# A change to a kernel

A Trainium2 kernel in raw Bass. Each change is traced through the code before it is run; then its result is given, and at the end why.

## The inputs

From the reference program:

~~~python
kernel_name = 'mk_vit_tower_d1_tok_img512_r4_1a7c7f'
~~~

The reference program's inputs, by name, type and shape:

~~~text
x: float32 [32, 1, 128, 128]
L0_tok_W1_w: float32 [128, 256]
L0_tok_W1_b: float32 [128]
L0_tok_W1_sw: float32 [128, 256]
L0_tok_W1_sb: float32 [128]
L0_tok_W2_w: float32 [128, 256]
L0_tok_W2_b: float32 [128]
L0_tok_W2_sw: float32 [128, 256]
L0_tok_W2_sb: float32 [128]
L0_tok_W3_w: float32 [128, 128]
L0_tok_W3_b: float32 [128]
L0_tok_eps_in1: float32 [256]
L0_tok_eps_out1: float32 [128]
L0_tok_eps_in2: float32 [256]
L0_tok_eps_out2: float32 [128]
L0_attn_kernel: float32 [24, 128, 64]
L0_attn_head_kernel: float32 [512, 128]
L0_ffn_ln_g: float32 [128]
L0_ffn_ln_b: float32 [128]
L0_ffn_w_r: float32 [8, 128]
L0_ffn_b_r: float32 [8]
L0_ffn_W1: float32 [8, 128, 512]
L0_ffn_b1: float32 [8, 512]
L0_ffn_W2: float32 [8, 512, 128]
L0_ffn_b2: float32 [8, 128]
~~~

## The kernel

This version passes the check below. Parts that the changes do not touch are left out, as marked.

~~~python
from contextlib import ExitStack
import concourse.bass as bass
from concourse import mybir
F32 = mybir.dt.float32
BF16 = mybir.dt.bfloat16
I32 = mybir.dt.int32
U32 = mybir.dt.uint32
ALU = mybir.AluOpType
ACT = mybir.ActivationFunctionType
AX_X = mybir.AxisListType.X
P = 128
IMAGES, SIDE, PATCH = 32, 128, 16
L = (SIDE // PATCH) ** 2
D = 128
PIX = PATCH * PATCH
NTOK = IMAGES * L
HEADS, HD = 8, 64
PAIRS = HEADS // 2
EXPERTS, HID = 8, 512
FC = HID // P
GROUP = 256
GROUPS = NTOK // GROUP
TILES = GROUP // P
IPG = GROUP // L
IPT = P // L
BANK = 512
EPS = 1e-5
ROWLEN = D + 1
EXPERT_TILE = 256
TAIL = 2 * GROUP + EXPERT_TILE
REGION = NTOK + TAIL
IDLE_ROWS = EXPERTS * REGION
TAIL_ROWS = EXPERTS * TAIL
C_IDENT = 0
C_UPPER = C_IDENT + P
C_POS = C_UPPER + P
C_IOTA = C_POS + D
C_EBASE = C_IOTA + TILES * EXPERTS
C_DEST = C_EBASE + TILES * EXPERTS
C_STEP = C_DEST + 2 * TILES
C_FULL = C_STEP + EXPERTS
C_BASE = C_FULL + EXPERTS
C_LOWER = C_BASE + EXPERTS
C_TAIL = C_LOWER + EXPERTS * EXPERTS
TAIL_R = TAIL // P
C_END = C_TAIL + EXPERTS * TAIL_R
T_W = 0
T_SW = T_W + 2 * 2 * P
T_EI = T_SW + 2 * 2 * P
T_VEC = T_EI + 4
T_W3 = T_VEC + 6
T_ROUTER = T_W3 + P
T_B1 = T_ROUTER + EXPERTS
T_END = T_B1 + EXPERTS * FC
R_EO = 0
R_B3 = R_EO + 2 * P
R_G = R_B3 + D
R_B = R_G + D
R_BR = R_B + D
R_B2 = R_BR + EXPERTS
R_END = R_B2 + EXPERTS * D
def constants():
# ... lines 63 to 73 left out
    c[:, C_IOTA:C_EBASE] = np.tile(np.arange(EXPERTS), TILES)
    c[:, C_EBASE:C_DEST] = np.tile(np.arange(EXPERTS) * REGION, TILES)
# ... lines 76 to 86 left out
def vit_tower(nc, patches, small, rows, attn, E_W1, E_W2, consts, out):
    rows_dram = nc.dram_tensor("expert_rows", [IDLE_ROWS + EXPERTS * EXPERT_TILE, ROWLEN], F32, kind="Internal").ap()
    mixed_dram = nc.dram_tensor("chosen_rows", [2 * NTOK + TAIL_ROWS, D], F32, kind="Internal").ap()
    ctx = ExitStack()
    with ctx:
        def sb(name, shape, dt=F32):
            return ctx.enter_context(nc.sbuf_tensor(name, shape, dt))
        def sem(name):
            return ctx.enter_context(nc.semaphore(name))
# ... lines 96 to 189 left out
        cnt = sb("cnt", [P, 2, EXPERTS])
        over = sb("over", [P, EXPERTS, EXPERTS])
        steps = sb("steps", [P, 2, EXPERTS])
        before = sb("before", [P, EXPERTS, EXPERTS])
# ... lines 194 to 196 left out
        work = [sb(f"work{n}", [P, 3, EXPERTS], I32) for n in range(2)]
        fill = sb("fill", [P, EXPERTS], I32)
        ring = sb("ring", [P, 2, 2, ROWLEN])
        xe = [sb(f"xe{h}", [P, ROWLEN]) for h in range(2)]
        xeT = sb("xeT", [P, EXPERT_TILE])
        hid = sb("hid", [P, FC, EXPERT_TILE])
        idx_next = sb("idx_next", [P, 2], U32)
        idx_now = [sb(f"idx_now{h}", [P, 1], U32) for h in range(2)]
# ... lines 205 to 207 left out
        ps = ctx.enter_context(nc.psum_tensor("ps", [P, 8, BANK], F32))
        S_BANK, V_BANK, PT_BANK, O_BANK, Z_BANK, N_BANK = 0, 2, 3, 4, 5, 7
        VALUES_BANKS = (V_BANK, O_BANK)
        ROUTER_BANK, ROWS_BANK = PT_BANK, S_BANK + 1
        HID_BANKS = (0, 1, 5, 6)
        names = """cst_in small_in rows_in attn_in x_in0 x_in1 x_in2 ew_in noise_a noise_step w_noise
            bias_ready posb bf_ready run0 tail_ready qkT_p qkTs
            embed_p gpre_ready up_ready clip_ready exp_ready num_ready den_ready log_ready rec_ready fac_step
            gu_ready gnu_ready mT_ready w3_p ln1_step ln1_ln ln1_guess xn_ready xnT_p xnT_ready
            z_p z_out s_p v_p vs_ready soft_max soft_sub soft_sum soft_rec e_ready prob_ready pt_p probT_ready pv_p
            o_ready wo_p h1_ready hh_ready hy_ready ln2_step ln2_ln ln2_guess send_step send_ready hft_p hfT_ready
            lg_p route_step gate_exp gate_step rank_p slot_ready scattered
            full_p full_step rest_p rest_step work_ready tail_out idle_out fill_p fill_step xe_in ring_free xe_ready xet_p xeT_ready hid_p
            hid_ready y_p ye_ready idx_step idx_ready0 idx_ready1 y_out0 y_out1 fin_in0 fin_in1 fin_in2 fin_in3 mix_step out_done passed""".split()
        s = {n: sem(n) for n in names}
        def wait(eng, name, g, per=1, k=0):
            if isinstance(g, int) and g < 0:
                return
            eng.wait_ge(s[name], g * per + k + 1)
        LN1, LN2, ROUTE = 9, 11, 16
        def entry(eng, n, what, lo, hi):
            return eng.value_load(work[n // EXPERTS][0:1, what, n % EXPERTS:n % EXPERTS + 1], min_val=lo, max_val=hi)
        def end_of(eng, n):
            if n % EXPERTS == 0:
                eng.wait_ge(s["work_ready"], n // EXPERTS + 1)
            return entry(eng, n, 0, 1, 6 * EXPERTS)
        def expert_steps(eng, step, between):
            first, end = 0, end_of(eng, 0)
            for n in range(2 * EXPERTS):
                after = []
                def load(n=n, after=after):
                    if n + 1 < 2 * EXPERTS:
                        after.append(end_of(eng, n + 1))
                with eng.Fori(first, end) as j:
                    step(n % EXPERTS, j, load)
                between(n)
                first, end = end, (after or [None])[0]
        def apart(eng):
            eng.sem_inc(s["passed"])
        def g_is_last(g):
            return isinstance(g, int) and g == GROUPS - 1
        FIRST_STEP, LOOP_FROM, LOOP_TO, LAST_STEP = -3, 2, GROUPS - 3, GROUPS - 1
        def rows_at(g):
            return N_BANK if g_is_last(g) else ROWS_BANK
        def router_at(g, col, width):
            bank, base = (N_BANK, GROUP) if g_is_last(g) else (ROUTER_BANK, 0)
            return ps[:, bank, base + col:base + col + width]
        def has(g):
            return not isinstance(g, int) or 0 <= g < GROUPS
        def all_steps(eng, step):
            for g in range(FIRST_STEP, LOOP_FROM):
                step(g)
            with eng.Fori(LOOP_FROM, LOOP_TO) as g:
                step(g)
            for g in range(LOOP_TO, LAST_STEP + 1):
                step(g)
        def h_at(g):
            return h_all[:, g, :, :] if isinstance(g, int) else \
                h_all[:].rearrange("p g i d -> p (g i) d")[:, bass.ds(g * TILES, TILES), :]
        def h_tile(g, i):
            return h_all[:, g, i, :] if isinstance(g, int) else \
                h_all[:].rearrange("p g i d -> p (g i d)")[:, bass.ds(g * (TILES * D) + i * D, D)]
        def ring_at(j):
            return ring[:].rearrange("p j h c -> p (j h) c")[:, bass.ds((j % 2) * 2, 2), :]
        def z_src(q):
            return ps[:, Z_BANK + (q + 1) % 2, :].rearrange("p (h b t) -> p h b t", h=2, b=IPG)
        def z_dst(q):
            return zs[:, :, 2 * q:2 * q + 2, :].rearrange("p b h t -> p h b t")
        block = ctx.enter_context(nc.Block())
        @block.sync
        def _(sp):
            sp.dma_start(sm[:], small).then_inc(s["small_in"], 16)
            sp.dma_start(row[:], rows.partition_broadcast(P)).then_inc(s["rows_in"], 16)
            sp.dma_start(at[:].rearrange("p a b c -> p (a b c)"), attn).then_inc(s["attn_in"], 16)
            sp.wait_ge(s["x_in2"], 16)
            sp.dma_start(ew1[:].rearrange("p e f -> p (e f)"), E_W1).then_inc(s["ew_in"], 16)
            sp.dma_start(ew2[:].rearrange("p e c d -> p (e c d)"), E_W2).then_inc(s["ew_in"], 16)
            sp.wait_ge(s["tail_ready"], 2)
            sp.dma_start(rows_dram[IDLE_ROWS:IDLE_ROWS + EXPERT_TILE, :].rearrange("(p r) c -> p r c", p=P),
                         tail[:, 0, 0:EXPERT_TILE // P, :]).then_inc(s["idle_out"], 16)
            sp.wait_ge(s["fill_step"], 1)
            for e in range(EXPERTS):
                n = sp.value_load(fill[0:1, e:e + 1], min_val=0, max_val=NTOK)
                dst = rows_dram[bass.ds(n + e * REGION, TAIL), :]
                sp.dma_start(dst.rearrange("(p r) c -> p r c", r=TAIL_R), tail[:, e, :, :])\
                    .then_inc(s["tail_out"], 16)
            def load_step(j, at_row):
                sp.wait_ge(s["ring_free"], j + 1)
                apart(sp)
                sp.dma_start(ring_at(j), rows_dram[bass.ds(at_row, EXPERT_TILE), :].rearrange("(h p) c -> p h c", p=P))\
                    .then_inc(s["xe_in"], 16)
                sp.wait_ge(s["xe_in"], (j + 1) * 16)
                apart(sp)
            total = 0
            sp.wait_ge(s["idle_out"], 16)
            sp.wait_ge(s["work_ready"], 1)
            for n in range(2 * EXPERTS):
                if n % EXPERTS == 0:
                    sp.wait_ge(s["scattered"], 16 * (GROUPS - 1 + n // EXPERTS) * 2 * TILES)
                if n == EXPERTS:
                    sp.wait_ge(s["work_ready"], 2)
                first_row = entry(sp, n, 2, 0, IDLE_ROWS)
                c = entry(sp, n, 1, 1, EXPERTS)
                with sp.Fori(0, c) as i:
                    load_step(i + total, i * EXPERT_TILE + first_row)
                total = entry(sp, n, 0, 1, 6 * EXPERTS)
            load_step(total, 0)
            load_step(total + 1, 0)
            for h in range(2):
                sp.wait_ge(s[f"y_out{h}"], (total + 1) * 16)
            ncol = 4
            mv_ = mixed_dram[0:2 * NTOK, :].rearrange("(k t p) d -> k p t d", k=2, p=P)
            for q in range(NTOK // P // ncol):
                cols = slice(ncol * q, ncol * q + ncol)
                sp.dma_start(first[:, cols, :], mv_[0][:, cols, :]).then_inc(s[f"fin_in{q}"], 16)
                sp.dma_start(second[:, cols, :], mv_[1][:, cols, :]).then_inc(s[f"fin_in{q}"], 16)
            ov = out.rearrange("a l d -> (a l) d").rearrange("(t p) d -> p t d", p=P)
            for q in range(NTOK // P // ncol):
                cols = slice(ncol * q, ncol * q + ncol)
                sp.wait_ge(s["mix_step"], 8 * (q + 1))
                sp.dma_start(ov[:, cols, :], first[:, cols, :]).then_inc(s["out_done"], 16)
            sp.wait_ge(s["out_done"], 16 * (NTOK // P // ncol))
        @block.gpsimd
        def _(pool):
# ... lines 332 to 341 left out
            def probabilities(g, i):
                wait(pool, "e_ready", g, TILES, i)
                wait(pool, "soft_rec", g, TILES, i)
                wait(pool, "pt_p", g - 1, TILES, i)
                pool.tensor_tensor(prob[:, i, :, :], sx[:, i, :, :],
                                   srec[:, i, :].unsqueeze(2).broadcast_to([P, HEADS, L]), ALU.mult)\
                    .then_inc(s["prob_ready"], 1)
            def rows_to_send(g):
                wait(pool, "hh_ready", g, TILES, 1)
                pool.tensor_tensor(hg[:], hh[:], g_row.unsqueeze(1).broadcast_to([P, TILES, D]), ALU.mult)\
                    .then_inc(s["send_step"], 1)
                if not (isinstance(g, int) and g == 0):
                    pool.wait_ge(s["scattered"], g * (32 * TILES))
                wait(pool, "hft_p", g - 1)
                pool.wait_ge(s["send_step"], g * 4 + 1)
                apart(pool)
                for k in range(2):
                    pool.tensor_copy(send[k][:, :, D], dest[:, k, :]).then_inc(s["send_step"], 1)
                pool.wait_ge(s["send_step"], g * 4 + 2)
                pool.tensor_tensor(send[0][:, :, 0:D], hg[:], b_row.unsqueeze(1).broadcast_to([P, TILES, D]),
                                   ALU.add).then_inc(s["send_ready"], 1)
                pool.wait_ge(s["send_step"], g * 4 + 4)
                apart(pool)
                pool.tensor_scalar(dest[:], dest[:], float(GROUP), None, ALU.add).then_inc(s["send_step"], 1)
            def scatter(g):
                wait(pool, "slot_ready", g)
                wait(pool, "send_ready", g, 2, 1)
                pool.wait_ge(s["send_step"], g * 4 + 5)
                apart(pool)
                if isinstance(g, int) and g == GROUPS - 2:
                    pool.wait_ge(s["tail_out"], 16 * EXPERTS)
                for n in range(2 * TILES):
                    scatter_tile(n)
            def scatter_tile(n):
                k, i = n // TILES, n % TILES
                pool.indirect_dma_start(rows_dram, bass.IndirectOffsetOnAxis(ap=slot[:, n:n + 1], axis=0),
                                        send[k][:, i, :], None).then_inc(s["scattered"], 16)
            def gate_times_up(g):
                wait(pool, "up_ready", g)
                wait(pool, "gnu_ready", g - 1)
                pool.tensor_tensor(gu[:], gpre[:], up[:], ALU.mult).then_inc(s["gu_ready"], 1)
            def times_numerator(g):
                wait(pool, "num_ready", g)
                wait(pool, "gu_ready", g)
                pool.tensor_tensor(gnu[:], gnum[:], gu[:], ALU.mult).then_inc(s["gnu_ready"], 1)
            def step(g):
                if has(g):
                    probabilities(g, 0)
                if has(g + 3):
                    gate_times_up(g + 3)
                if has(g):
                    probabilities(g, 1)
                if has(g - 1):
                    rows_to_send(g - 1)
                if has(g + 3):
                    times_numerator(g + 3)
                if has(g - 1):
                    scatter(g - 1)
            all_steps(pool, step)
            rows_to_send(GROUPS - 1)
            pool.wait_ge(s["tail_ready"], 2)
            for h in range(2):
                pool.dma_start(mixed_dram[2 * NTOK + h * P:2 * NTOK + (h + 1) * P, :], tail[:, 0, 0, 0:D])\
                    .then_inc(s[f"y_out{h}"], 16)
            def results(e, j, load_end):
                for h in range(2):
                    pool.wait_ge(s["ye_ready"], j * 2 + h + 3)
                    apart(pool)
                    pool.indirect_dma_start(
                        mixed_dram, bass.IndirectOffsetOnAxis(ap=idx_now[h][:, 0:1], axis=0),
                        ye[h][:], None).then_inc(s[f"y_out{h}"], 16)
                load_end()
            def last_rows(n):
                if n == 2:
                    wait(pool, "slot_ready", GROUPS - 1)
                    wait(pool, "send_ready", GROUPS - 1, 2, 1)
                if 2 <= n < 2 + 2 * TILES:
                    scatter_tile(n - 2)
            expert_steps(pool, results, last_rows)
        @block.scalar
        def _(act):
            act.dma_start(cst[:], consts).then_inc(s["cst_in"], 16)
            for n, (a, b) in enumerate(((0, GROUP), (GROUP, 4 * GROUP), (4 * GROUP, NTOK))):
                act.dma_start(xT[:, :, a:b], patches[:, :, a:b]).then_inc(s[f"x_in{n}"], 16)
            act.preload_act_table(ACT.Sqrt)
            act.wait_ge(s["small_in"], 16)
            ei_in = sm[:, T_EI:T_VEC]
# ... lines 429 to 447 left out
            def linears_out(g):
                wait(act, "embed_p", g)
                wait(act, "gu_ready", g - 1)
                act.activation(gpre[:], ps[:, Z_BANK, 0:GROUP], ACT.Identity, bias=bias_tok[:, 0:1])\
                    .then_inc(s["gpre_ready"], 1)
                act.activation(up[:], ps[:, Z_BANK, GROUP:2 * GROUP], ACT.Identity, bias=bias_tok[:, 1:2])\
                    .then_inc(s["up_ready"], 1)
            def gate_exp(g):
                wait(act, "clip_ready", g)
                act.activation(gexp[:], gclip[:], ACT.Exp).then_inc(s["exp_ready"], 1)
            def gate_guess(g):
                wait(act, "den_ready", g)
                act.activation(glog[:], gden[:], ACT.Ln).then_inc(s["log_ready"], 1)
                wait(act, "log_ready", g)
                act.activation(grec[:], glog[:], ACT.Exp, scale=-1.0).then_inc(s["rec_ready"], 1)
            def norm1(g):
                wait(act, "ln1_step", g, LN1, 5)
                act.activation(ln1[:], ve1[:], ACT.Ln).then_inc(s["ln1_ln"], 1)
                wait(act, "ln1_ln", g)
                act.activation(r1[:], ln1[:], ACT.Exp, scale=-0.5).then_inc(s["ln1_guess"], 1)
            def norm1_out(g):
                wait(act, "xnT_p", g)
                wait(act, "v_p", g - 1, TILES, 1)
                act.activation(xnT[:], ps[:, N_BANK, GROUP:2 * GROUP], ACT.Copy).then_inc(s["xnT_ready"], 1)
            def z_out(g, q):
                wait(act, "z_p", g, 4, q)
                act.activation(z_dst(q), z_src(q), ACT.Copy).then_inc(s["z_out"], 1)
            def values(g, i):
                wait(act, "v_p", g, TILES, i)
                wait(act, "pv_p", g - 1, TILES, i)
                act.activation(vs[:, i].rearrange("p b a k -> p (b a k)"), ps[:, VALUES_BANKS[i], :], ACT.Copy)\
                    .then_inc(s["vs_ready"], 1)
            def expo(g, i):
                wait(act, "soft_sub", g, TILES, i)
                act.activation(sx[:, i].rearrange("p h t -> p (h t)"), sx[:, i].rearrange("p h t -> p (h t)"),
                               ACT.Exp).then_inc(s["e_ready"], 1)
            def probs_out(g, i):
                wait(act, "pt_p", g, TILES, i)
                wait(act, "pv_p", g - 1, TILES, i)
                act.activation(probT[:, i].rearrange("p a b -> p (a b)"), ps[:, PT_BANK, :], ACT.Copy)\
                    .then_inc(s["probT_ready"], 1)
            def o_out(g, i):
                wait(act, "pv_p", g, TILES, i)
                wait(act, "wo_p", g - 1)
                act.activation(oT[:, i].rearrange("p a b -> p (a b)"), ps[:, O_BANK, :], ACT.Copy)\
                    .then_inc(s["o_ready"], 1)
            def norm2(g):
                wait(act, "ln2_step", g, LN2, 5)
                act.activation(ln2[:], ve2[:], ACT.Ln).then_inc(s["ln2_ln"], 1)
                wait(act, "ln2_ln", g)
                act.activation(r2[:], ln2[:], ACT.Exp, scale=-0.5).then_inc(s["ln2_guess"], 1)
            def norm2_out(g):
                wait(act, "ln2_step", g, LN2, 10)
                wait(act, "send_step", g - 1, 4, 1)
                apart(act)
                for i in range(TILES):
                    act.activation(hh[:, i, :], h_tile(g, i), ACT.Identity, scale=rstd2[:, 1, i:i + 1],
                                   bias=shift2[:, 1, i:i + 1]).then_inc(s["hh_ready"], 1)
            def add_norm2(g):
                wait(act, "hh_ready", g, TILES, 1)
                apart(act)
                for i in range(TILES):
                    act.activation(h_tile(g, i), h_tile(g, i), ACT.Identity, scale=grow2[:, i:i + 1],
                                   bias=shift2[:, 0, i:i + 1]).then_inc(s["hy_ready"], 1)
            def send_copy(g):
                wait(act, "send_ready", g, 2, 0)
                act.activation(send[1][:, :, 0:D], send[0][:, :, 0:D], ACT.Copy).then_inc(s["send_ready"], 1)
            def hfT_out(g):
                wait(act, "hft_p", g)
                act.activation(hfT[:].rearrange("p i t -> p (i t)"), ps[:, rows_at(g), 0:GROUP], ACT.Copy)\
                    .then_inc(s["hfT_ready"], 1)
            def step(g):
                if has(g):
                    expo(g, 0)
# ... lines 522 to 553 left out
                    z_out(g + 1, 3)
                if has(g - 1):
                    hfT_out(g - 1)
                    add_norm2(g - 1)
                if has(g):
                    o_out(g, 1)
            act.wait_ge(s["bias_ready"], 1)
            all_steps(act, step)
            norm2(GROUPS - 1)
            norm2_out(GROUPS - 1)
            add_norm2(GROUPS - 1)
            act.preload_act_table(ACT.Gelu)
            def hidden(e, j, load_end):
                for f in range(FC):
                    act.wait_ge(s["hid_p"], j * FC + f + 1)
                    act.activation(hid[:, f, :], ps[:, HID_BANKS[f], 0:EXPERT_TILE], ACT.Gelu,
                                   bias=sm[:, T_B1 + e * FC + f:T_B1 + e * FC + f + 1])\
                        .then_inc(s["hid_ready"], 1)
                load_end()
            def last_rows(n):
                if n == 0:
                    send_copy(GROUPS - 1)
                    hfT_out(GROUPS - 1)
            expert_steps(act, hidden, last_rows)
            wait(act, "route_step", GROUPS - 1, ROUTE, 3)
            act.activation(ediff[:], diff[:], ACT.Exp).then_inc(s["gate_exp"], 1)
        @block.vector
        def _(dve):
            dve.wait_ge(s["cst_in"], 16)
            dve.tensor_copy(upper[:], cst[:, C_UPPER:C_UPPER + P]).then_inc(s["bf_ready"], 1)
            dve.wait_ge(s["noise_a"], 6)
# ... lines 585 to 604 left out
            def newton(name, g, per, k, ve, r, n, to):
                dve.scalar_tensor_tensor(n, r, -0.5, r, ALU.mult, ALU.mult).then_inc(s[name], 1)
                wait(dve, name, g, per, k)
                dve.tensor_tensor(n, n, ve, ALU.mult).then_inc(s[name], 1)
                wait(dve, name, g, per, k + 1)
                dve.scalar_tensor_tensor(to, n, 1.5, r, ALU.add, ALU.mult).then_inc(s[name], 1)
                wait(dve, name, g, per, k + 2)
            def gate_clip(g):
                wait(dve, "gpre_ready", g)
                dve.tensor_scalar(gclip[:], gpre[:], 20.0, None, ALU.min).then_inc(s["clip_ready"], 1)
            def gate_fraction(g):
                wait(dve, "exp_ready", g)
                dve.scalar_tensor_tensor(gnum[:], gexp[:], 2.0, gexp[:], ALU.add, ALU.mult).then_inc(s["num_ready"], 1)
                wait(dve, "num_ready", g)
                dve.tensor_scalar(gden[:], gnum[:], 2.0, None, ALU.add).then_inc(s["den_ready"], 1)
            def gated(g):
                wait(dve, "rec_ready", g)
                dve.scalar_tensor_tensor(gleft[:], gden[:], -1.0, grec[:], ALU.mult, ALU.mult)\
                    .then_inc(s["fac_step"], 1)
                wait(dve, "fac_step", g, 2, 0)
                dve.scalar_tensor_tensor(gfac[:], gleft[:], 2.0, grec[:], ALU.add, ALU.mult)\
                    .then_inc(s["fac_step"], 1)
                wait(dve, "fac_step", g, 2, 1)
                wait(dve, "gnu_ready", g)
                wait(dve, "w3_p", g - 1)
                dve.tensor_tensor(mT[:], gfac[:], gnu[:], ALU.mult).then_inc(s["mT_ready"], 1)
            def token_norm(g):
# ... lines 632 to 645 left out
                wait(dve, "ln1_step", g, LN1, 4)
                dve.tensor_scalar(ve1[:], mv1[:, :, 1], EPS, None, ALU.add).then_inc(s["ln1_step"], 1)
            def token_norm_out(g):
                wait(dve, "ln1_guess", g)
                newton("ln1_step", g, LN1, 6, ve1[:], r1[:], n1[:], rstd1[:])
                wait(dve, "xnT_p", g - 1)
                for i in range(TILES):
                    ins = dve.tensor_scalar(xn[:, i, :], h_tile(g, i), mv1[:, i, 0:1], rstd1[:, i:i + 1],
                                            ALU.subtract, ALU.mult)
                    ins.then_inc(s["xn_ready"], 1)
# ... lines 656 to 663 left out
            def soft_b(g, i):
                wait(dve, "e_ready", g, TILES, i)
                dve.tensor_reduce(ssum[:, i, :], sx[:, i], AX_X, ALU.add).then_inc(s["soft_sum"], 1)
                wait(dve, "soft_sum", g, TILES, i)
                dve.reciprocal(srec[:, i, :], ssum[:, i, :]).then_inc(s["soft_rec"], 1)
            def residual(g):
                wait(dve, "wo_p", g)
                h = h_at(g)
                dve.tensor_tensor(h, ps[:, V_BANK, 0:GROUP].rearrange("p (i d) -> p i d", i=TILES), h, ALU.add)\
                    .then_inc(s["h1_ready"], 1)
            def norm2_a(g):
                wait(dve, "h1_ready", g)
                for i in range(TILES):
                    dve.bn_stats(st2[:, i, :], h_tile(g, i)).then_inc(s["ln2_step"], 1)
                for i in range(TILES):
                    wait(dve, "ln2_step", g, LN2, i)
                    apart(dve)
                    dve.bn_aggr(mv2[:, i, :], st2[:, i, :]).then_inc(s["ln2_step"], 1)
                wait(dve, "ln2_step", g, LN2, 3)
                dve.tensor_scalar(ve2[:, 0, :], mv2[:, :, 1], EPS, None, ALU.add).then_inc(s["ln2_step"], 1)
                wait(dve, "ln2_step", g, LN2, 4)
                dve.scalar_tensor_tensor(ve2[:, 1, :], ve2[:, 0, :], EPS, mv2[:, :, 1], ALU.mult, ALU.add)\
                    .then_inc(s["ln2_step"], 1)
            def norm2_b(g):
                wait(dve, "ln2_guess", g)
                wait(dve, "hy_ready", g - 1, TILES, 1)
                newton("ln2_step", g, LN2, 6, ve2[:], r2[:], n2[:], rstd2[:])
                dve.scalar_tensor_tensor(shift2[:], rstd2[:], -1.0, mv2[:, :, 0].unsqueeze(1).broadcast_to([P, 2, TILES]),
                                         ALU.mult, ALU.mult).then_inc(s["ln2_step"], 1)
                dve.tensor_scalar(grow2[:], rstd2[:, 0, :], 1.0, None, ALU.add).then_inc(s["ln2_step"], 1)
            def route_a(g):
                def done(k):
                    wait(dve, "route_step", g, ROUTE, k)
                wait(dve, "lg_p", g)
                dve.tensor_tensor(lg[:], router_at(g, 0, TILES * EXPERTS).rearrange("p (i e) -> p i e", i=TILES),
                                  br_row.unsqueeze(1).broadcast_to([P, TILES, EXPERTS]), ALU.add)\
                    .then_inc(s["route_step"], 1)
                done(0)
                apart(dve)
                for i in range(TILES):
                    dve.max(top[:, i, :], lg[:, i, :]).then_inc(s["route_step"], 1)
                done(2)
                dve.tensor_tensor(diff_at(g), top[:, :, 1], top[:, :, 0], ALU.subtract).then_inc(s["route_step"], 1)
                for i in range(TILES):
                    dve.max_index(topi[:, i, :], top[:, i, :], lg[:, i, :]).then_inc(s["route_step"], 1)
                done(5)
                dve.tensor_copy(topf[:], topi[:, :, 0:2]).then_inc(s["route_step"], 1)
                done(6)
                iota = cst[:, C_IOTA:C_EBASE].rearrange("p (i e) -> p i e", i=TILES)
                for k in range(2):
                    dve.tensor_tensor(onehot[:, k], iota, topf[:, :, k].unsqueeze(2).broadcast_to([P, TILES, EXPERTS]),
                                      ALU.is_equal).then_inc(s["route_step"], 1)
                wait(dve, "rank_p", g - 1)
                dve.tensor_copy(run[:, 0, :], run[:, TILES, :]).then_inc(s["route_step"], 1)
                done(8)
                dve.tensor_tensor(picks[:], onehot[:, 0], onehot[:, 1], ALU.add).then_inc(s["route_step"], 1)
                for i in range(TILES):
                    done(10 + i)
                    dve.tensor_tensor(run[:, i + 1, :], run[:, i, :], picks[:, i, :], ALU.add)\
                        .then_inc(s["route_step"], 1)
            def route_b(g):
                def done(k):
                    wait(dve, "route_step", g, ROUTE, k)
                wait(dve, "rank_p", g)
                dve.tensor_tensor(slot8[:], router_at(g, 32, TILES * EXPERTS).rearrange("p (i e) -> p i e", i=TILES),
                                  cst[:, C_EBASE:C_DEST].rearrange("p (i e) -> p i e", i=TILES), ALU.add)\
                    .then_inc(s["route_step"], 1)
                done(13)
                dve.tensor_tensor(slotk[:], onehot[:], slot8[:].unsqueeze(1).broadcast_to([P, 2, TILES, EXPERTS]),
                                  ALU.mult).then_inc(s["route_step"], 1)
                done(14)
                dve.tensor_reduce(slotf[:], slotk[:], AX_X, ALU.add).then_inc(s["route_step"], 1)
                done(15)
                if not (isinstance(g, int) and g == 0):
                    dve.wait_ge(s["scattered"], g * (32 * TILES))
                dve.tensor_copy(slot[:], slotf[:].rearrange("p k i -> p (k i)")).then_inc(s["slot_ready"], 1)
            def diff_at(g):
                return diff[:, g * TILES:(g + 1) * TILES] if isinstance(g, int) else \
                    diff[:, bass.ds(g * TILES, TILES)]
            def step(g):
# ... lines 744 to 747 left out
                if has(g - 1):
                    norm2_a(g - 1)
                if has(g):
                    soft_b(g, 1)
                if has(g + 3):
                    gate_clip(g + 3)
                if has(g - 1):
                    norm2_b(g - 1)
                if has(g + 2):
                    token_norm(g + 2)
                if has(g + 3):
                    gate_fraction(g + 3)
                if has(g + 2):
                    token_norm_out(g + 2)
                if has(g + 3):
                    gated(g + 3)
                if has(g - 1):
                    route_a(g - 1)
                if has(g):
                    residual(g)
                if has(g - 1):
                    route_b(g - 1)
                if isinstance(g, int) and g == GROUPS - 2:
                    dve.wait_ge(s["fill_p"], 1)
                    dve.tensor_copy(fill[:], router_at(g - 1, 64, EXPERTS)).then_inc(s["fill_step"], 1)
            all_steps(dve, step)
            lower = cst[:, C_LOWER:C_TAIL].rearrange("p (a b) -> p a b", a=EXPERTS)
            def by_expert(v):
                return v.unsqueeze(1).broadcast_to([P, EXPERTS, EXPERTS])
            def full_steps():
                def done(k):
                    dve.wait_ge(s["full_step"], k)
                dve.wait_ge(s["full_p"], 1)
                dve.tensor_copy(cnt[:, 0], router_at(GROUPS - 2, 64, EXPERTS)).then_inc(s["full_step"], 1)
                done(1)
                dve.tensor_tensor(over[:], cnt[:, 0].unsqueeze(2).broadcast_to([P, EXPERTS, EXPERTS]),
                                  by_expert(cst[:, C_FULL:C_BASE]), ALU.is_ge).then_inc(s["full_step"], 1)
                done(2)
                dve.tensor_reduce(steps[:, 0], over[:], AX_X, ALU.add).then_inc(s["full_step"], 1)
                done(3)
                dve.scalar_tensor_tensor(before[:], by_expert(steps[:, 0]), 1.0, lower, ALU.max, ALU.mult)\
                    .then_inc(s["full_step"], 1)
                dve.tensor_scalar(work_f[:, 0, 1, :], steps[:, 0], 1.0, None, ALU.max).then_inc(s["full_step"], 1)
                dve.scalar_tensor_tensor(rel[:], steps[:, 0], 1.0, cst[:, C_BASE:C_LOWER], ALU.min, ALU.mult)\
                    .then_inc(s["full_step"], 1)
                done(4)
                dve.tensor_reduce(work_f[:, 0, 0, :], before[:], AX_X, ALU.add).then_inc(s["full_step"], 1)
                done(6)
                dve.tensor_scalar(work_f[:, 0, 2, :], rel[:], float(IDLE_ROWS), None, ALU.add)\
                    .then_inc(s["full_step"], 1)
                done(8)
                dve.tensor_copy(work[0][:], work_f[:, 0]).then_inc(s["work_ready"], 1)
            def rest_steps():
                def done(k):
                    dve.wait_ge(s["rest_step"], k)
                dve.wait_ge(s["rest_p"], 1)
                dve.tensor_copy(cnt[:, 1], router_at(GROUPS - 1, 64, EXPERTS)).then_inc(s["rest_step"], 1)
                done(1)
                dve.tensor_tensor(over[:], cnt[:, 1].unsqueeze(2).broadcast_to([P, EXPERTS, EXPERTS]),
                                  by_expert(cst[:, C_STEP:C_FULL]), ALU.is_gt).then_inc(s["rest_step"], 1)
                done(2)
                dve.tensor_reduce(rel[:], over[:], AX_X, ALU.add).then_inc(s["rest_step"], 1)
                done(3)
                dve.tensor_tensor(steps[:, 1], rel[:], steps[:, 0], ALU.subtract).then_inc(s["rest_step"], 1)
                done(4)
                dve.scalar_tensor_tensor(before[:], by_expert(steps[:, 1]), 1.0, lower, ALU.max, ALU.mult)\
                    .then_inc(s["rest_step"], 1)
                dve.tensor_scalar(work_f[:, 1, 1, :], steps[:, 1], 1.0, None, ALU.max).then_inc(s["rest_step"], 1)
                dve.scalar_tensor_tensor(work_f[:, 1, 2, :], steps[:, 0], float(EXPERT_TILE),
                                         cst[:, C_EBASE:C_EBASE + EXPERTS], ALU.mult, ALU.add)\
                    .then_inc(s["rest_step"], 1)
                done(5)
                dve.tensor_reduce(ends[:], before[:], AX_X, ALU.add).then_inc(s["rest_step"], 1)
                done(8)
                dve.tensor_scalar(work_f[:, 1, 0, :], ends[:], work_f[:, 0, 0, EXPERTS - 1:EXPERTS], None, ALU.add)\
                    .then_inc(s["rest_step"], 1)
                done(9)
                dve.tensor_copy(work[1][:], work_f[:, 1]).then_inc(s["work_ready"], 1)
            norm2_a(GROUPS - 1)
            full_steps()
            norm2_b(GROUPS - 1)
            dve.nop().then_inc(s["ring_free"], 2)
            dve.nop().then_inc(s["ye_ready"], 2)
            def fetch(j):
                dve.wait_ge(s["xe_in"], (j + 1) * 16)
                src = ring_at(j)
                dve.tensor_copy(xe[0][:], src[:, 0, :]).then_inc(s["xe_ready"], 1)
                dve.tensor_copy(xe[1][:], src[:, 1, :]).then_inc(s["ring_free"], 1)
            def turned(j):
                dve.wait_ge(s["xet_p"], j + 1)
                dve.tensor_copy(xeT[:], ps[:, 2, 0:EXPERT_TILE]).then_inc(s["xeT_ready"], 1)
            def next_places(j):
                dve.wait_ge(s["xe_ready"], j + 1)
                dve.tensor_copy(idx_next[:, 0:1], xe[0][:, D:D + 1]).then_inc(s["idx_step"], 1)
                dve.wait_ge(s["ring_free"], j + 3)
                dve.tensor_copy(idx_next[:, 1:2], xe[1][:, D:D + 1]).then_inc(s["idx_step"], 1)
                dve.wait_ge(s["idx_step"], j * 2 + 2)
            fetch(0)
            turned(0)
            next_places(0)
            fetch(1)
            def results(e, j, load_end):
                dve.wait_ge(s["hid_p"], j * FC + FC)
                turned(j + 1)
                load_end()
                for h in range(2):
                    dve.wait_ge(s[f"y_out{h}"], j * 16 + 16)
                    dve.tensor_copy(idx_now[h][:], idx_next[:, h:h + 1]).then_inc(s[f"idx_ready{h}"], 1)
                    dve.wait_ge(s["y_p"], j * 2 + h + 1)
                    dve.tensor_tensor(ye[h][:], ps[:, 3 + h, 0:D], b2_row[:, e, :], ALU.add)\
                        .then_inc(s["ye_ready"], 1)
                for h in range(2):
                    dve.wait_ge(s[f"idx_ready{h}"], j + 1)
                next_places(j + 1)
                fetch(j + 2)
            def last_rows(n):
                if n == 1:
                    route_a(GROUPS - 1)
                if n == 2:
                    route_b(GROUPS - 1)
                    rest_steps()
            expert_steps(dve, results, last_rows)
            dve.wait_ge(s["hy_ready"], GROUPS * TILES)
            dve.wait_ge(s["gate_exp"], 1)
            dve.tensor_scalar(eone[:], ediff[:], 1.0, None, ALU.add).then_inc(s["gate_step"], 1)
            dve.wait_ge(s["gate_step"], 1)
            dve.reciprocal(gates[:, 0], eone[:]).then_inc(s["gate_step"], 1)
            dve.wait_ge(s["gate_step"], 2)
            dve.tensor_tensor(gates[:, 1], gates[:, 0], ediff[:], ALU.mult).then_inc(s["gate_step"], 1)
            dve.wait_ge(s["gate_step"], 3)
# ... lines 878 to 888 left out
        def _(pe):
# ... lines 890 to 911 left out
            def xT_at(g, k):
                return xT[:, k, g * GROUP:(g + 1) * GROUP] if isinstance(g, int) else \
                    xT[:].rearrange("p k t -> p (k t)")[:, bass.ds(g * GROUP + k * NTOK, GROUP)]
# ... lines 915 to 921 left out
            def turn_norm(g):
                for i in range(TILES):
                    wait(pe, "xn_ready", g, TILES, i)
                    last = pe.transpose(ps[:, N_BANK, GROUP + i * P:GROUP + (i + 1) * P], xn[:, i, :], ident)
                last.then_inc(s["xnT_p"], 1)
# ... lines 927 to 963 left out
            def turn_probs(g, i):
                wait(pe, "prob_ready", g, TILES, i)
                if i == 0:
                    wait(pe, "probT_ready", g - 1, TILES, 1)
                    wait(pe, "route_step", g - 2, ROUTE, 13)
                    if g_is_last(g):
                        pe.wait_ge(s["fill_step"], 1)
                else:
                    wait(pe, "probT_ready", g, TILES, 0)
# ... lines 973 to 996 left out
            def turn_rows(g):
                wait(pe, "send_ready", g, 2, 0)
                if not g_is_last(g):
                    wait(pe, "soft_sub", g + 1, TILES, 1)
                for i in range(TILES):
                    last = pe.transpose(ps[:, rows_at(g), i * P:(i + 1) * P], send[0][:, i, 0:D], ident)
                last.then_inc(s["hft_p"], 1)
            def logits(g):
                wait(pe, "hfT_ready", g)
                if not g_is_last(g):
                    wait(pe, "probT_ready", g + 1, TILES, 1)
                for i in range(TILES):
                    last = pe.matmul(router_at(g, i * EXPERTS, EXPERTS), hfT[:, i, :],
                                     wrT, start=True, stop=True)
                last.then_inc(s["lg_p"], 1)
            def ranks(g):
                wait(pe, "route_step", g, ROUTE, 12)
                if isinstance(g, int) and g == 0:
                    pe.wait_ge(s["bf_ready"], 2)
                o = router_at(g, 32, TILES * EXPERTS)
                pe.matmul(o, upper[:], picks[:].rearrange("p i e -> p (i e)"), start=True, stop=False)
                pe.matmul(o, ones[:], run[:, 0:TILES, :].rearrange("p i e -> p (i e)"), start=False, stop=True)\
                    .then_inc(s["rank_p"], 1)
            def count(g, signal):
                wait(pe, "route_step", g, ROUTE, 13)
                pe.matmul(router_at(g, 64, EXPERTS), ones[:], run[:, TILES, :], start=True, stop=True)\
                    .then_inc(s[signal], 1)
            def step(g):
# ... lines 1025 to 1051 left out
                    logits(g - 1)
                if has(g + 2):
                    turn_norm(g + 2)
                if has(g):
                    out_project(g)
                if has(g - 1):
                    ranks(g - 1)
                if isinstance(g, int) and g == GROUPS - 2:
                    count(g - 1, "fill_p")
                if g_is_last(g):
                    count(g - 1, "full_p")
            all_steps(pe, step)
            pe.wait_ge(s["ew_in"], 32)
            pe.wait_ge(s["full_step"], 1)
            wait(pe, "h1_ready", GROUPS - 1)
            def turn(j):
                pe.wait_ge(s["xe_ready"], j + 1)
                pe.transpose(ps[:, 2, 0:P], xe[0][:, 0:D], ident)
                pe.wait_ge(s["ring_free"], j + 3)
                pe.transpose(ps[:, 2, P:2 * P], xe[1][:, 0:D], ident).then_inc(s["xet_p"], 1)
            turn(0)
            def expert(e, j, load_end):
                load_end()
                pe.wait_ge(s["xeT_ready"], j + 1)
                for f in range(FC):
                    pe.matmul(ps[:, HID_BANKS[f], 0:EXPERT_TILE],
                              ew1[:, e, f * P:(f + 1) * P], xeT[:], start=True, stop=True)\
                        .then_inc(s["hid_p"], 1)
                turn(j + 1)
                for f in range(FC):
                    pe.wait_ge(s["hid_ready"], j * FC + f + 1)
                    if f == 0:
                        pe.wait_ge(s["ye_ready"], j * 2 + 2)
                    for h in range(2):
                        last = pe.matmul(ps[:, 3 + h, 0:D], hid[:, f, h * P:(h + 1) * P], ew2[:, e, f, :],
                                         start=(f == 0), stop=(f == FC - 1))
                        if f == FC - 1:
                            last.then_inc(s["y_p"], 1)
            def last_rows(n):
                if n == 0:
                    turn_rows(GROUPS - 1)
                if n == 1:
                    logits(GROUPS - 1)
                if n == 2:
                    ranks(GROUPS - 1)
                    count(GROUPS - 1, "rest_p")
            expert_steps(pe, expert, last_rows)
def _laid_out(i):
    import numpy as np
    def t(name):
        return np.asarray(i[name])
    def cols(v, n):
        return v.reshape(n, P).T
    tok, ffn = "L0_tok_", "L0_ffn_"
    patches = t("x").reshape(IMAGES, SIDE // PATCH, PATCH, SIDE // PATCH, PATCH).transpose(2, 4, 0, 1, 3)
    patches = patches.reshape(2, P, NTOK).transpose(1, 0, 2)
    def linear(w):
        return t(tok + w).T.reshape(2, P, P).transpose(1, 0, 2).reshape(P, 2 * P)
    small = np.concatenate(
        [linear("W1_w"), linear("W2_w"), linear("W1_sw"), linear("W2_sw"),
         cols(t(tok + "eps_in1"), 2), cols(t(tok + "eps_in2"), 2)]
        + [cols(t(tok + n), 1) for n in ("W1_b", "W2_b", "W1_sb", "W2_sb", "eps_out1", "eps_out2")]
        + [t(tok + "W3_w").T, t(ffn + "w_r").T, cols(t(ffn + "b1").reshape(-1), EXPERTS * FC)], axis=1)
    rows = np.concatenate([t(tok + "eps_out1"), t(tok + "eps_out2"), t(tok + "W3_b"), t(ffn + "ln_g"),
                           t(ffn + "ln_b"), t(ffn + "b_r"), t(ffn + "b2").reshape(-1)])
    k = t("L0_attn_kernel").reshape(PAIRS, 2, 3, D, HD)
    q_and_k = [k[:, :, n].transpose(1, 3, 0, 2).reshape(P, PAIRS * D) for n in range(2)]
    v = k[:, :, 2].transpose(2, 1, 0, 3).reshape(D, HEADS * HD)
    wo = t("L0_attn_head_kernel").reshape(PAIRS, P, D).transpose(1, 0, 2).reshape(P, PAIRS * D)
    attn = np.concatenate(q_and_k + [v, wo], axis=1)
    w1 = t(ffn + "W1").transpose(1, 0, 2).reshape(D, EXPERTS * HID)
    w2 = t(ffn + "W2").reshape(EXPERTS, FC, P, D).transpose(2, 0, 1, 3).reshape(P, EXPERTS * FC * D)
    return {"patches": patches, "small": small, "rows": rows, "attn": attn, "w1": w1, "w2": w2,
            "constants": constants()}
def kernel(**inputs):
# ... lines 1127 to 1132 left out
    for name, a in _laid_out(inputs).items():
        a = _np.ascontiguousarray(a)
        arrays[f"in_{name}_dram"] = a
        args.append(nc.dram_tensor(f"in_{name}_dram", a.shape, _mybir.dt.from_np(a.dtype), kind="ExternalInput").ap())
    args.append(nc.dram_tensor("out_0_dram", (IMAGES, L, D), F32, kind="ExternalOutput").ap())
# ... lines 1138 to 1141 left out
~~~

## The check

Each version is built for the chip and then run in the instruction-level simulator with its race detector on. The run must end, and the outputs must be finite and agree with the reference within bounds. A version can fail by a data race, a semaphore race, a deadlock, NaN or inf, wrong values, a read of memory that it has not written, or a refusal by the build. The simulator fills memory that was never written with NaN and refuses most reads of bytes that still belong to an earlier tile.

## Change 1, to the kernel above

~~~diff
--- before.py
+++ after.py
@@ -217,7 +217,7 @@
             z_p z_out s_p v_p vs_ready soft_max soft_sub soft_sum soft_rec e_ready prob_ready pt_p probT_ready pv_p
             o_ready wo_p h1_ready hh_ready hy_ready ln2_step ln2_ln ln2_guess send_step send_ready hft_p hfT_ready
             lg_p route_step gate_exp gate_step rank_p slot_ready scattered
-            full_p full_step rest_p rest_step work_ready tail_out idle_out fill_p fill_step xe_in ring_free xe_ready xet_p xeT_ready hid_p
+            full_step rest_p rest_step work_ready tail_out idle_out fill_p fill_step xe_in ring_free xe_ready xet_p xeT_ready hid_p
             hid_ready y_p ye_ready idx_step idx_ready0 idx_ready1 y_out0 y_out1 fin_in0 fin_in1 fin_in2 fin_in3 mix_step out_done passed""".split()
         s = {n: sem(n) for n in names}
         def wait(eng, name, g, per=1, k=0):
@@ -285,34 +285,41 @@
             sp.wait_ge(s["tail_ready"], 2)
             sp.dma_start(rows_dram[IDLE_ROWS:IDLE_ROWS + EXPERT_TILE, :].rearrange("(p r) c -> p r c", p=P),
                          tail[:, 0, 0:EXPERT_TILE // P, :]).then_inc(s["idle_out"], 16)
-            sp.wait_ge(s["fill_step"], 1)
+            sp.wait_ge(s["fill_step"], 2)
             for e in range(EXPERTS):
                 n = sp.value_load(fill[0:1, e:e + 1], min_val=0, max_val=NTOK)
                 dst = rows_dram[bass.ds(n + e * REGION, TAIL), :]
                 sp.dma_start(dst.rearrange("(p r) c -> p r c", r=TAIL_R), tail[:, e, :, :])\
                     .then_inc(s["tail_out"], 16)
-            def load_step(j, at_row):
+            def load_step(j, at_row, load_entries):
                 sp.wait_ge(s["ring_free"], j + 1)
                 apart(sp)
                 sp.dma_start(ring_at(j), rows_dram[bass.ds(at_row, EXPERT_TILE), :].rearrange("(h p) c -> p h c", p=P))\
                     .then_inc(s["xe_in"], 16)
+                load_entries()
                 sp.wait_ge(s["xe_in"], (j + 1) * 16)
                 apart(sp)
-            total = 0
+            def entries(n):
+                if n % EXPERTS == 0:
+                    sp.wait_ge(s["work_ready"], n // EXPERTS + 1)
+                return entry(sp, n, 2, 0, IDLE_ROWS), entry(sp, n, 1, 1, EXPERTS), entry(sp, n, 0, 1, 6 * EXPERTS)
+            total, (first_row, c, end) = 0, entries(0)
             sp.wait_ge(s["idle_out"], 16)
-            sp.wait_ge(s["work_ready"], 1)
+            sp.wait_ge(s["scattered"], 16 * (GROUPS - 2) * 2 * TILES)
             for n in range(2 * EXPERTS):
-                if n % EXPERTS == 0:
-                    sp.wait_ge(s["scattered"], 16 * (GROUPS - 1 + n // EXPERTS) * 2 * TILES)
                 if n == EXPERTS:
-                    sp.wait_ge(s["work_ready"], 2)
-                first_row = entry(sp, n, 2, 0, IDLE_ROWS)
-                c = entry(sp, n, 1, 1, EXPERTS)
+                    sp.wait_ge(s["scattered"], 16 * GROUPS * 2 * TILES)
+                after = []
+                def load_entries(n=n, after=after):
+                    if n + 1 < 2 * EXPERTS:
+                        after.extend(entries(n + 1))
                 with sp.Fori(0, c) as i:
-                    load_step(i + total, i * EXPERT_TILE + first_row)
-                total = entry(sp, n, 0, 1, 6 * EXPERTS)
-            load_step(total, 0)
-            load_step(total + 1, 0)
+                    load_step(i + total, i * EXPERT_TILE + first_row, load_entries)
+                total = end
+                if after:
+                    first_row, c, end = after
+            load_step(total, 0, lambda: None)
+            load_step(total + 1, 0, lambda: None)
             for h in range(2):
                 sp.wait_ge(s[f"y_out{h}"], (total + 1) * 16)
             ncol = 4
@@ -398,7 +405,6 @@
                 if has(g - 1):
                     scatter(g - 1)
             all_steps(pool, step)
-            rows_to_send(GROUPS - 1)
             pool.wait_ge(s["tail_ready"], 2)
             for h in range(2):
                 pool.dma_start(mixed_dram[2 * NTOK + h * P:2 * NTOK + (h + 1) * P, :], tail[:, 0, 0, 0:D])\
@@ -412,11 +418,14 @@
                         ye[h][:], None).then_inc(s[f"y_out{h}"], 16)
                 load_end()
             def last_rows(n):
-                if n == 2:
+                if n == 0:
+                    rows_to_send(GROUPS - 1)
+                if n == 3:
                     wait(pool, "slot_ready", GROUPS - 1)
                     wait(pool, "send_ready", GROUPS - 1, 2, 1)
-                if 2 <= n < 2 + 2 * TILES:
-                    scatter_tile(n - 2)
+                if n in (3, 4):
+                    for tile in range(TILES):
+                        scatter_tile((n - 3) * TILES + tile)
             expert_steps(pool, results, last_rows)
         @block.scalar
         def _(act):
@@ -560,8 +569,6 @@
             act.wait_ge(s["bias_ready"], 1)
             all_steps(act, step)
             norm2(GROUPS - 1)
-            norm2_out(GROUPS - 1)
-            add_norm2(GROUPS - 1)
             act.preload_act_table(ACT.Gelu)
             def hidden(e, j, load_end):
                 for f in range(FC):
@@ -572,6 +579,9 @@
                 load_end()
             def last_rows(n):
                 if n == 0:
+                    norm2_out(GROUPS - 1)
+                    add_norm2(GROUPS - 1)
+                if n == 1:
                     send_copy(GROUPS - 1)
                     hfT_out(GROUPS - 1)
             expert_steps(act, hidden, last_rows)
@@ -761,6 +771,8 @@
                     token_norm_out(g + 2)
                 if has(g + 3):
                     gated(g + 3)
+                if g_is_last(g):
+                    return
                 if has(g - 1):
                     route_a(g - 1)
                 if has(g):
@@ -769,17 +781,16 @@
                     route_b(g - 1)
                 if isinstance(g, int) and g == GROUPS - 2:
                     dve.wait_ge(s["fill_p"], 1)
-                    dve.tensor_copy(fill[:], router_at(g - 1, 64, EXPERTS)).then_inc(s["fill_step"], 1)
-            all_steps(dve, step)
+                    dve.tensor_copy(cnt[:, 0], router_at(g - 1, 64, EXPERTS)).then_inc(s["fill_step"], 1)
+                    dve.wait_ge(s["fill_step"], 1)
+                    dve.tensor_copy(fill[:], cnt[:, 0]).then_inc(s["fill_step"], 1)
             lower = cst[:, C_LOWER:C_TAIL].rearrange("p (a b) -> p a b", a=EXPERTS)
             def by_expert(v):
                 return v.unsqueeze(1).broadcast_to([P, EXPERTS, EXPERTS])
             def full_steps():
                 def done(k):
-                    dve.wait_ge(s["full_step"], k)
-                dve.wait_ge(s["full_p"], 1)
-                dve.tensor_copy(cnt[:, 0], router_at(GROUPS - 2, 64, EXPERTS)).then_inc(s["full_step"], 1)
-                done(1)
+                    dve.wait_ge(s["full_step"], k - 1)
+                dve.wait_ge(s["fill_step"], 1)
                 dve.tensor_tensor(over[:], cnt[:, 0].unsqueeze(2).broadcast_to([P, EXPERTS, EXPERTS]),
                                   by_expert(cst[:, C_FULL:C_BASE]), ALU.is_ge).then_inc(s["full_step"], 1)
                 done(2)
@@ -823,9 +834,6 @@
                     .then_inc(s["rest_step"], 1)
                 done(9)
                 dve.tensor_copy(work[1][:], work_f[:, 1]).then_inc(s["work_ready"], 1)
-            norm2_a(GROUPS - 1)
-            full_steps()
-            norm2_b(GROUPS - 1)
             dve.nop().then_inc(s["ring_free"], 2)
             dve.nop().then_inc(s["ye_ready"], 2)
             def fetch(j):
@@ -842,10 +850,17 @@
                 dve.wait_ge(s["ring_free"], j + 3)
                 dve.tensor_copy(idx_next[:, 1:2], xe[1][:, D:D + 1]).then_inc(s["idx_step"], 1)
                 dve.wait_ge(s["idx_step"], j * 2 + 2)
+            all_steps(dve, step)
+            route_a(GROUPS - 2)
+            full_steps()
             fetch(0)
+            residual(GROUPS - 1)
+            norm2_a(GROUPS - 1)
             turned(0)
             next_places(0)
             fetch(1)
+            route_b(GROUPS - 2)
+            norm2_b(GROUPS - 1)
             def results(e, j, load_end):
                 dve.wait_ge(s["hid_p"], j * FC + FC)
                 turned(j + 1)
@@ -861,10 +876,11 @@
                 next_places(j + 1)
                 fetch(j + 2)
             def last_rows(n):
-                if n == 1:
+                if n == 2:
                     route_a(GROUPS - 1)
-                if n == 2:
+                if n == 3:
                     route_b(GROUPS - 1)
+                if n == 4:
                     rest_steps()
             expert_steps(dve, results, last_rows)
             dve.wait_ge(s["hy_ready"], GROUPS * TILES)
@@ -1058,11 +1074,9 @@
                     ranks(g - 1)
                 if isinstance(g, int) and g == GROUPS - 2:
                     count(g - 1, "fill_p")
-                if g_is_last(g):
-                    count(g - 1, "full_p")
             all_steps(pe, step)
             pe.wait_ge(s["ew_in"], 32)
-            pe.wait_ge(s["full_step"], 1)
+            wait(pe, "route_step", GROUPS - 2, ROUTE, 13)
             wait(pe, "h1_ready", GROUPS - 1)
             def turn(j):
                 pe.wait_ge(s["xe_ready"], j + 1)
@@ -1088,12 +1102,13 @@
                         if f == FC - 1:
                             last.then_inc(s["y_p"], 1)
             def last_rows(n):
-                if n == 0:
+                if n == 1:
                     turn_rows(GROUPS - 1)
-                if n == 1:
+                if n == 2:
                     logits(GROUPS - 1)
-                if n == 2:
+                if n == 3:
                     ranks(GROUPS - 1)
+                if n == 4:
                     count(GROUPS - 1, "rest_p")
             expert_steps(pe, expert, last_rows)
 def _laid_out(i):
~~~

### Trace

1. The diff, hunk by hunk.
 - Names: semaphore `full_p` goes.
 - SP: the fill wait goes from `fill_step` 1 to 2. `load_step` gets a callback that loads the next work entries inside the loop. The first scatter wait becomes 16*(GROUPS-2)*2*TILES, the second is placed at n == EXPERTS.
 - Pool: `rows_to_send(GROUPS - 1)` moves to `last_rows(0)`; the last four scatters move to n = 3 and 4, two each.
 - ACT: `norm2_out`/`add_norm2` of the last group move to n = 0, `send_copy`/`hfT_out` to n = 1.
 - DVE step: an early return at the last g drops `route_a(6)`, `residual(7)` and `route_b(6)` from it. `cnt[:, 0]` is now filled at g = 6 and copied to `fill`.
 - DVE `full_steps`: no PSUM copy, `done(k)` waits for k-1.
 - DVE prologue: reordered among `fetch(0)`, `turned(0)`, `route_a(6)`, `route_b(6)`, residual and norm.
 - DVE `last_rows`: cases at 2, 3, 4.
 - PE: `count(g - 1, "full_p")` goes; the wait before `turn(0)` becomes `wait(pe, "route_step", GROUPS - 2, ROUTE, 13)`; the cases of `last_rows` shift by one.

2. Constants. NTOK = 32*64 = 2048, GROUPS = 8, TILES = 2, ROUTE = 16. `wait` asks for g*per + k + 1.

3. `full_p`. Its printed users were the DVE wait and the PE count, and both are removed. No printed use of the name remains.

4. SP counts. Does the first phase read rows not yet scattered? `cnt[:, 0]` comes from `count(5, "fill_p")`, so it covers groups 0 to 5. The wait is 16*6*4 = 384, exactly six groups of four scatters. Could a DMA of group 6 fill that count early? `route_b(6)` has `dve.wait_ge(s["scattered"], g * (32 * TILES))`, which is 384, before it writes `slot`, and `scatter(6)` waits for `slot_ready`. So no group 6 increment precedes 384. Full tiles lie below `cnt`, tail fills start at `cnt`, and an expert without a full tile takes IDLE_ROWS, covered by `idle_out`. Those ranges are disjoint.

5. `fill_step`. DVE increments twice, with `dve.wait_ge(s["fill_step"], 1)` between the copies, so `fill` reads a landed `cnt`. SP waits for 2 and loads `fill`. Both operands are SBUF on the Vector engine, which is legal. PE's `turn_probs` wait for `fill_step` 1 covers the PSUM read, which is the first copy.

6. `full_steps` numbering. The increments are over 1, reduce 2, before 3, work_f 4, rel 5, reduce 6, idle add 7. `done(2)` waits for 1, `done(3)` for 2, `done(4)` for 3, `done(6)` for 5, `done(8)` for 7. Each matches its producer, since one copy was removed and one was subtracted.

7. SP entries inside the loop. At n = 7 the callback waits for `work_ready` 2 after one load is issued. `rest_steps` runs after DVE finishes n = 4, whose last fetch needs load end_4 + 1. The first load of n = 7 has index end_6, at least end_4 + 2, so the needed load has already been waited on. This place alone gives no cycle.

8. The new PE wait. What exactly does `route_step` index 13 of group 6 name? Threshold: 6*16 + 13 + 1 = 110. Groups 0 to 5 give 96. The increments of `route_a(6)` are: logits add, index 0; two `max`, 1 and 2; diff, 3; two `max_index`, 4 and 5; `topf`, 6; two `onehot`, 7 and 8; the run copy, 9; `picks`, 10; two run adds, 11 and 12. That is 13 increments, bringing the semaphore to 109. The check in the code agrees: `done(10 + i)` precedes the adds, and `ranks` waits for index 12, the last add.

9. So 110 needs one more increment, the first of `route_b(6)`: `dve.tensor_tensor(slot8[:], router_at(g, 32, ...` followed by `done(13)`. Index 13 is the add to `slot8`, in `route_b`, not in `route_a`.

10. Where does DVE issue `route_b(6)` now? `step(7)` returns at `if g_is_last(g): return`, before its `route_b(g - 1)`. The new text is: `all_steps`, `route_a(6)`, `full_steps()`, `fetch(0)`, `residual(7)`, `norm2_a(7)`, `turned(0)`, `next_places(0)`, `fetch(1)`, `route_b(6)`. So `turned(0)` stands before the only issue of `route_b(6)`.

11. What does `turned(0)` wait for? `dve.wait_ge(s["xet_p"], j + 1)`, which is `xet_p` >= 1. The printed increment of `xet_p` is on the second transpose in PE's `turn(j)`. `turn(0)` follows, in PE's program, `wait(pe, "route_step", GROUPS - 2, ROUTE, 13)`.

12. Can either side pass by another route? PE reaches the new wait: `step(7)` gives `logits(6)`, and `route_a(6)` answers with `route_step` 109. `ranks(6)` needs 6*16 + 12 + 1 = 109 and is met. `out_project(7)` supplies `wo_p` for the residual; its body is left out. Then PE needs 110 and stops. DVE meanwhile goes through `full_steps`, `fetch(0)`, the residual and `norm2_a`, and stops in `turned(0)`. A semaphore wait holds the later instructions of the same program, and the Trainium skill states the Vector queue as strict FIFO. For TensorE it allows only LDWEIGHTS to be pulled ahead of in-flight MATMULs; that does not let the transpose pass the `wait_ge`.

13. The other printed increments of `route_step` are all inside `route_a` and `route_b`, so nothing else raises it from 109. The left-out lines of DVE `step` are at its head; ROUTE = 16 equals the 13 + 3 printed increments, so an extra one there would upset every group's count.

14. Is there an earlier stop? DVE `step(7)` up to the return needs group 7's softmax and group 6's norm, whose producers keep their places. `fetch(0)` needs SP load 0: `ring_free` starts at 2 from the nop, now placed before `all_steps`; `work_ready` 1 comes from `full_steps`; `scattered` 384 comes from groups 0 to 5; `idle_out` comes from an early DMA. Pool waits in `scatter(6)` for `slot_ready` 6, which also hangs on `route_b(6)`, but load 0 does not need it. So the cycle is reached.

15. PSUM up to there: `turn(0)` uses bank 2 and also waits for `h1_ready`, after the residual reads V_BANK. `route_a(6)` reads the router bank after `lg_p`. No printed line shows a conflict before the stop.

16. The remaining moves. Pool's `rows_to_send(7)` at n = 0 waits for `hh_ready`, supplied by ACT's `last_rows(0)`, and would be met if the loops ran. `send_copy` at n = 1 precedes PE's `logits` at n = 2. They are not reached.

17. Weighing. Certain on every schedule: PE waits for the `slot8` increment of `route_b(6)` before `turn(0)`, and DVE waits for `turn(0)`'s `xet_p` before `route_b(6)`. Nothing met earlier competes. The forecast is a deadlock between PE and DVE, with Pool, ACT and SP held behind them.

Verdict before the run: it deadlocks (chance of passing: 3 in 100).

### Result

The version deadlocked.

~~~text
DeadlockException: Deadlock detected!
simulate(): machine quiescent with 9 timeline(s) still parked — deadlock:
  Core 0: PE waits for DVE, DVE waits for PE.
  The program has branches, so an instruction said to be still to come may never run.
  Core 0: PE is stuck at I-6138 (EventSemaphore, just before kernel.py:1083): route_step (Sem165) is 109 and must be >= 110. DVE I-3900 (TensorTensor, kernel.py:738) would add 1, but comes 6 instructions after I-3890, where DVE is stuck; 18 more instructions would add to it.
  Core 0: DVE is stuck at I-3890 (TensorCopy, kernel.py:846): xet_p (Sem182) is 0 and must be >= 1. PE I-6141 (Matmult, kernel.py:1085) would add 1, but comes 2 instructions after I-6138, where PE is stuck; 16 more instructions would add to it.
  Core 0: PL is stuck at I-1512 (EventSemaphore, just before kernel.py:384): slot_ready (Sem169) is 6 and must be >= 7. DVE I-3907 (TensorCopy, kernel.py:749) would add 1, but comes 10 instructions after I-3890, where DVE is stuck; 1 more instruction would add to it.
  Core 0: SP is stuck at I-225 (EventSemaphore, just before kernel.py:297): ring_free (Sem180) is 3 and must be >= 4. DVE I-3898 (TensorCopy, kernel.py:843) would add 1, but comes 5 instructions after I-3890, where DVE is stuck; 16 more instructions would add to it.
  Core 0: ACT is stuck at I-2546 
~~~

## Trying a fix

Steps 8 to 12 found this cycle: PE at I-6138 has route_step 109 and needs 110; DVE at I-3890 has xet_p 0 and needs 1. The wait protects ROUTER_BANK, bank 3; turn(0) writes bank 2, so the wait belongs after turn(0).

~~~diff
--- before.py
+++ after.py
@@ -1077,5 +1077,4 @@
             all_steps(pe, step)
             pe.wait_ge(s["ew_in"], 32)
-            wait(pe, "route_step", GROUPS - 2, ROUTE, 13)
             wait(pe, "h1_ready", GROUPS - 1)
             def turn(j):
@@ -1085,4 +1084,5 @@
                 pe.transpose(ps[:, 2, P:2 * P], xe[1][:, 0:D], ident).then_inc(s["xet_p"], 1)
             turn(0)
+            wait(pe, "route_step", GROUPS - 2, ROUTE, 13)
             def expert(e, j, load_end):
                 load_end()
~~~

turn(0) now raises xet_p, so DVE can pass turned(0) and issue route_b(6). PE still waits for 110 before any write to bank 3, and h1_ready still protects bank 2. fetch(1) needs only SP load 1. The shifted last_rows chains, traced through n = 4, close no cycle. The remaining risk is a race or a wrong count in the expert loop that the deadlock hid. Chance of passing: 86 in 100.

The patched version passed the check.

The pass bears out the cycle: with `turn(0)` above the wait, `route_b(6)` is issued, and no race or wrong count appeared behind the deadlock; the patched version was not run on a chip. The patch cures the fault and keeps the change. The wait for 110 still stands ahead of the first expert's hidden-layer matmuls, although they write banks 0, 1, 5 and 6 and not bank 3. Issuing `route_b(GROUPS - 2)` before `turned(0)` is another place, untested.

## Why change 1 failed

The deciding rule is program order in each engine's stream, from the code: a wait may not stand in front of an instruction on which the awaited increment itself depends. Before the change `route_b(6)` ran inside `all_steps`, and between its own `all_steps` and `turn(0)` PE waited only for `ew_in`, `full_step` and `h1_ready`. The Trainium skill names an unsatisfiable set of semaphore waits as a cause of hangs, so a chip would hang too (not run).

The trace in hindsight. The forecast of the deadlock was right, and steps 8 to 12 decided it. One detail of step 1 is false: PE's cases of `last_rows` do not all shift by one, since `count(GROUPS - 1, "rest_p")` goes from n = 2 to n = 4; the forecast does not rest on it. The result settles the doubt of step 14, whether another stop comes first, and it shows Pool held at `slot_ready` as that step said. The `ring_free` of 3 is the nop's 2 plus the one of `fetch(0)`, so SP got past load 0. Step 12 rested on left-out lines for `out_project`, and step 13 on the unseen head of DVE `step`; the message agrees with both. The patched version passed, which bears out steps 7 and 16: the moves that the deadlock kept from running close no cycle of their own.

To carry over. When instructions or waits of an engine are moved, count which instruction supplies the exact value of each semaphore wait on the partner engine, and check that this instruction does not stand behind a wait that can be met, directly or through other engines, only after the partner has passed its own wait.
